# A change to a kernel

A Trainium2 kernel in raw Bass. Each change is traced through the code before it is run; then its result is given, and at the end why.

## The inputs

From the reference program:

~~~python
kernel_name = 'mk_recurrent_d1_jaxref_r8_9c4b99'
~~~

The reference program's inputs, by name, type and shape:

~~~text
L0_attn_u: float32 [2, 1024, 512]
L0_attn_Lambda_ri: float32 [64, 2]
L0_attn_p_ri: float32 [64, 2]
L0_attn_q_ri: float32 [64, 2]
L0_attn_Vc_ri: float32 [64, 64, 2]
L0_attn_Ct_ri: float32 [1, 64, 2]
L0_attn_Bp: float32 [64, 1]
L0_attn_D: float32 [1]
L0_attn_log_step: float32 [1]
L0_ffn_w1: float32 [1376, 512]
L0_ffn_w3: float32 [1376, 512]
L0_ffn_w2: float32 [512, 1376]
L0_ffn_lora_A1: float32 [16, 512]
L0_ffn_lora_B1: float32 [1376, 16]
L0_ffn_lora_A3: float32 [16, 512]
L0_ffn_lora_B3: float32 [1376, 16]
L0_ffn_lora_A2: float32 [16, 1376]
L0_ffn_lora_B2: float32 [512, 16]
~~~

## The kernel

This version passes the check below. Parts that the changes do not touch are left out, as marked.

~~~python
from contextlib import ExitStack
import numpy as np
import concourse.bass as bass
from concourse import mybir
ALU = mybir.AluOpType
ACT = mybir.ActivationFunctionType
AXIS = mybir.AxisListType
F32 = mybir.dt.float32
F32R = mybir.dt.float32r
P = 128
D = 512
HID = 1376
R = 16
LORA_SCALE = 2.0
ROWS = 2048
NS = 64
BLK = 512
NBLK = ROWS // BLK
RT = BLK // P
DC = D // P
HT = (HID + P - 1) // P
EPS = 1e-5
COS, MASK, SIGN, MINUS_HALF, EULER, MINUS_ONE, EPSILON, EYE = 0, 8, 10, 11, 13, 14, 18, 24
MINUS_LOG_STEP, TWO_OVER_STEP, MINUS_RE, MINUS_IM = 0, 1, 2, 3
def hs(j):
    return min(P, HID - j * P)
PAIRED_FROM = 3
def group(t):
    if t < PAIRED_FROM:
        return t, hs(t)
    t0 = t - (t - PAIRED_FROM) % 2
    return t0, hs(t0) + hs(t0 + 1)
def group_end(t):
    return t if t < PAIRED_FROM else group(t)[0] + 1
def part_chunks(t):
    if t < PAIRED_FROM:
        return range(DC)
    h = t - group(t)[0]
    return range(h * DC // 2, (h + 1) * DC // 2)
def part_cols(t):
    return len(part_chunks(t)) * group(t)[1]
LINE = 256
def tile_units(t0):
    return -(-group(t0)[1] * 4 // LINE) * LINE // 4
JOINT = HT - 2
LAST = HID - (HT - 1) * P
APART = P // 2
SHARED = LAST - APART
JOINT_COLS = 2 * group(JOINT)[1]
JOINT_HI = {1: 0, 3: P + LAST}
JOINT_GATE, JOINT_LAST, JOINT_UP = (0, 2 * P + 2 * P), (P, 3 * P + 2 * P), (2 * P, 4 * P + 2 * P)
JOINT_APART = 3 * P
def up_units():
    tail = np.arange(JOINT * P, HID)
    return np.concatenate([np.arange(JOINT * P), tail[P + APART:], tail[:P], tail[P:P + APART]])
def w13_starts():
    at, top = {}, 0
    for t0 in sorted({group(t)[0] for t in range(HT)}):
        if t0 == JOINT:
            at[1, t0] = top
            top += DC * 2 * JOINT_COLS * 4
            continue
        for kind in (1, 3):
            at[kind, t0] = top
            top += 2 * DC * tile_units(t0) * 4
    return at, top
W13_AT, W13_BYTES = w13_starts()
PART_AT = [sum(part_cols(u) for u in range(t)) for t in range(HT)]
EARLY_TILES, EARLY_UNITS = 2, slice(2 * P, 5 * P)
WIDE = EARLY_UNITS.stop - EARLY_UNITS.start
REST = HID - EARLY_UNITS.stop
EARLY_ST, EARLY_MV = 2 * D + EARLY_TILES * P, D + 2 * WIDE
LATE_ST, LATE_MV = HID - EARLY_TILES * P, 2 * REST
EARLY_COLS = EARLY_ST + EARLY_MV
LORA_COLS = EARLY_COLS + LATE_ST + LATE_MV
STACK_PARTS = ((0, EARLY_ST), (EARLY_ST, EARLY_COLS), (EARLY_COLS, EARLY_COLS + LATE_ST), (EARLY_COLS + LATE_ST, LORA_COLS))
def a_col(kind, n):
    if kind == 2:
        return 2 * D + n * P if n < EARLY_TILES else EARLY_COLS + (n - EARLY_TILES) * P
    return (0 if kind == 1 else D) + n * P
def b_col(kind, t0):
    if kind == 2:
        return EARLY_ST
    other = 0 if kind == 1 else 1
    if t0 * P < EARLY_UNITS.stop:
        return EARLY_ST + D + other * WIDE + t0 * P - EARLY_UNITS.start
    return EARLY_COLS + LATE_ST + other * REST + t0 * P - EARLY_UNITS.stop
FIRST_COLS = {1: 2 * D, 3: 2 * D + 2 * P}
LORA_FIRST = 2 * D + 4 * P
LANES_EARLY, LANES = EARLY_COLS * R // P, LORA_COLS * R // P
STACK = ((1, 0), (0, 1), (0, 0))
STACK_STEP = P // R
FACTORS_BY_DVE = 832
PLAIN = {1: 1, 3: 1, 2: -1}
A_FIRST = {1: 0, 3: D}
FOLD_FIRST = [(1, 0), (3, 0), (1, 1), (3, 1)]
def folds(place, j):
    if j == 0 or j == HT - 1:
        return []
    if j == 1:
        return {"gate": [(2, 0), (1, 2)], "up": [(3, 2), (1, 3)], "down": [(2, 1)]}[place]
    if j == 2:
        return {"gate": [(1, 4)], "up": [(3, 3), (3, 4)], "down": [(2, 2)]}[place]
    if place == "down":
        return [(2, j)] if j < HT - 2 else [(2, HT - 2), (2, HT - 1)]
    return [(1 if place == "gate" else 3, j + 2)] if j < HT - 2 else []
FOLDS = FOLD_FIRST + [f for j in range(HT) for p in ("gate", "up", "down") for f in folds(p, j)]
FOLD_NO = {f: n for n, f in enumerate(FOLDS)}
POOL_LO = [(1, 3), (3, 3), (3, 4)]
DVE_LO = [f for f in FOLDS if f not in POOL_LO]
NORM_AT_FIRST = {(HT - 1, "up"): (0,), (HT - 1, "down"): (1,), "out": (2, 3)}
SPLIT_AT_FIRST = {(HT - 1, "down"): (0,), "out": (1, 2, 3)}
NORM_AT = {(5, "down"): (0,), (6, "down"): (1,), (7, "down"): (2,), (8, "down"): (3,), "out": ()}
SPLIT_AT = {(6, "down"): (0,), (7, "down"): (1,), (8, "down"): (2,), (9, "down"): (3,), "out": ()}
MOMENTS_AT_FIRST = {(4, "down"): (0,), (5, "down"): (1,), (6, "down"): (2, 3)}
MOMENTS_AT = {(r, "down"): (r,) for r in range(RT)}
RECIPROCAL_AT = [(2, "down"), (3, "down")]
KAPPA_AT = (4, "down")
K_PRODUCTS_AT = {(7, "gate"): (0, 1, 2), (7, "up"): (3,)}
K_SUMS_AT = {(7, "up"): slice(0, 2), (8, "gate"): slice(2, 4)}
TOEPLITZ_AT, TOEPLITZ_LO_AT = (9, "down"), (10, "gate")
K_PARTS = D // P
MIX_AT = {(3, "gate"): (0,), (5, "gate"): (1,), (6, "gate"): (2,), (7, "gate"): (3,)}
PAIRS = ((0, 1), (0, 2), (1, 2))
PAIR_AT, PAIR_LO_AT = {(4, "gate"): 0, (5, "gate"): 1, (7, "gate"): 2}, {(4, "up"): 0, (5, "up"): 1, (7, "up"): 2}
PRODUCTS_AT = {2: ((0, 0), (1, 1)), 4: ((0, 1),), 5: ((2, 2),), 6: ((0, 2),)}
PRODUCTS = 5
def spare_uses():
    uses = [("fold", f) for f in FOLD_FIRST]
    for j in range(HT):
        for place in ("gate", "up", "down"):
            uses += [("fold", f) for f in folds(place, j)]
            if (j, place) == KAPPA_AT:
                uses.append(("kappa",))
    return uses
def spare_table():
    table, count = {}, [0, 0]
    for n, use in enumerate(spare_uses()):
        table[use] = (n % 2, count[n % 2])
        count[n % 2] += 1
    for c in (0, 1):
        table["conv", 0, c] = (c, count[c])
    return table
SPARE = spare_table()
def spare(b, use, first):
    if first:
        return SPARE[use]
    bank, n = SPARE["conv", 0, use[2]]
    return bank, n + b
def s4_constants():
    L = D
# ... lines 152 to 160 left out
    powers = np.tile([-0.5, -0.5, np.e, -1.0, -1.0, -1.0, -1.0, EPS, EPS], (P, 1))
# ... lines 162 to 168 left out
def build(nc, x, xT, w1, w3, w2, lora, lora_early, lora_late, s4_lanes, s4_vc, s4_bp, s4_scalars, trig, lanes, dft, outT):
    ctx = ExitStack()
    with ctx:
        base = (nc.sbuf_base + 63) // 64 * 64
        def at(name, shape, off, dt=F32):
            return nc.alloc_sbuf_tensor_at(name, shape, dt, offset=base + off)
        top = [0]
        def put(name, shape, dt=F32, line=32):
            off = (top[0] + line - 1) // line * line
            top[0] = off + int(np.prod(shape[1:])) * 4
            return at(name, shape, off, dt)
# ... lines 180 to 251 left out
        k_row = nc.dram_tensor("k_row", [1, P + D], F32, kind="Internal")
        k_dram = nc.dram_tensor("k_scratch", [P, P + D], F32, kind="Internal")
        coef_dram = nc.dram_tensor("coef_scratch", [D], F32, kind="Internal")
        scales_dram = nc.dram_tensor("scales_scratch", [2, BLK], F32, kind="Internal")
        def bank(name):
            return ctx.enter_context(nc.psum_tensor(name, [P, BLK], F32))
# ... lines 258 to 261 left out
        OUT_ORDER, LAST_ORDER = (3, 2, 1, 0), (3, 0, 1, 2)
        HALVES = (slice(0, BLK // 2), slice(BLK // 2, BLK))
        last_halves = (conv[LAST_ORDER[3]], f[LAST_ORDER[0]])
        def sem(name):
            return ctx.enter_context(nc.semaphore(name))
# ... lines 267 to 272 left out
        s4_in, trig_in, bvec_in, dft_in = sem("s4_in"), sem("trig_in"), sem("bvec_in"), sem("dft_in")
        res0_in, res_in = sem("res0_in"), sem("res_in")
        scale_rows_in, tz_in = sem("scale_rows_in"), sem("tz_in")
        out_done, scales_stored, k_stored = sem("out_done"), sem("scales_stored"), sem("k_stored")
        stats_done, stats_seen, moments_ready = sem("stats_done"), sem("stats_seen"), sem("moments_ready")
        eps_added, rstd_ready, shift_step, shift_ready = map(sem, ("eps_added", "rstd_ready", "shift_step", "shift_ready"))
        first_eps, first_rstd, first_shift = sem("first_eps"), sem("first_rstd"), sem("first_shift")
        half_set, factors_dve, factors_pool = sem("half_set"), sem("factors_dve"), sem("factors_pool")
        xn_ready, xt_turned = sem("xn_ready"), sem("xt_turned")
        scaled, normed = sem("scaled"), sem("normed")
        xhi_done, xlo_done = sem("xhi_done"), sem("xlo_done")
        fold_ready, fold_added, whi_done = sem("fold_ready"), sem("fold_added"), sem("whi_done")
        wlo_done, wlo_pool = sem("wlo_done"), sem("wlo_pool")
        spread_hi, spread_lo = sem("spread_hi"), sem("spread_lo")
        spare_free = [sem("spare_free0"), sem("spare_free1")]
        h1_ready, h3_ready, silu_done, g_done = map(sem, ("h1_ready", "h3_ready", "silu_done", "g_done"))
        ghi_done, glo_done, g_used = map(sem, ("ghi_done", "glo_done", "g_used"))
        shared_moved, apart_moved, ups_added = sem("shared_moved"), sem("apart_moved"), sem("ups_added")
        g_cleared, table_loaded = sem("g_cleared"), sem("table_loaded")
        conv_ready, f_ready, gate_done, conv_used, res_done = map(
            sem, ("conv_ready", "f_ready", "gate_done", "conv_used", "res_done"))
        small_ready, den_ready, mag_ready, inv_ready, res_ready = map(
            sem, ("small_ready", "den_ready", "mag_ready", "inv_ready", "res_ready"))
        v_ready, kappa_ready, kappa_copied, coef_ready = map(sem, ("v_ready", "kappa_ready", "kappa_copied", "coef_ready"))
        coef_stored, coef_row_in = sem("coef_stored"), sem("coef_row_in")
        k_products, k_summed, k_done, k_spread = map(sem, ("k_products", "k_summed", "k_done", "k_spread"))
        tz_hi, tz_lo = sem("tz_hi"), sem("tz_lo")
        s4_step = sem("s4_step")
        pads_cleared = sem("pads_cleared")
        tsum_added, tsum_hi, tsum_done = sem("tsum_added"), sem("tsum_hi"), sem("tsum_done")
        prod_ready, mix_step, mix_done = sem("prod_ready"), sem("mix_step"), sem("mix_done")
        pair_step, pair_cast, pair_ready = sem("pair_step"), sem("pair_cast"), sem("pair_ready")
        joint = w13[:, W13_AT[1, JOINT] // 4:W13_BYTES // 4].rearrange("p (c u) -> p c u", c=DC)
        def joint_lows(j):
            c0, c1 = part_chunks(j)[0], part_chunks(j)[-1] + 1
            n = SHARED + P
            return [(joint[:, c0:c1, JOINT_LAST[1] + LAST:JOINT_LAST[1] + LAST + n], slice(0, n),
                     joint[:, c0:c1, JOINT_HI[3]:JOINT_HI[3] + n]),
                    (joint[:, c0:c1, JOINT_APART + APART:JOINT_APART + P], slice(n, n + APART),
                     joint[:, c0:c1, JOINT_APART:JOINT_APART + APART])]
        def w13_tile(kind, j, hl):
            t0 = group(j)[0]
            if t0 == JOINT:
                s = (JOINT_GATE if kind == 1 else JOINT_UP)[hl]
                return joint[:, :, s:s + P]
            n = DC * tile_units(t0)
            s = W13_AT[kind, t0] // 4 + hl * n
            u = (j - t0) * P
            return w13[:, s:s + n].rearrange("p (c u) -> p c u", c=DC)[:, :, u:u + P]
        def folded(kind, j, hl):
            if kind == 2:
                return w2f[0:hs(j), j, hl, :]
            t0, units = group(j)
            chunks = part_chunks(j)
            if t0 == JOINT:
                s = JOINT_HI[kind] if hl == 0 else JOINT_GATE[1]
                return joint[:, chunks[0]:chunks[-1] + 1, s:s + units]
            n = DC * tile_units(t0)
            s = W13_AT[kind, t0] // 4 + hl * n
            return w13[:, s:s + n].rearrange("p (c u) -> p c u", c=DC)[:, chunks[0]:chunks[-1] + 1, 0:units]
        def raw_slot(kind, j):
            return (kind - 1) * 2 + j % 2
        def raw_tile(kind, j):
            s = raw_slot(kind, j)
            if kind == 2:
                return raw[0:hs(j), s, :]
            return raw[:, s, 0:part_cols(j)].rearrange("p (c u) -> p c u", u=group(j)[1])
        def fold_cols(kind, j):
            return D if kind == 2 else part_cols(j)
        def wait_split(eng, kind, j):
            if (kind, j) in POOL_LO:
                eng.wait_ge(wlo_pool, POOL_LO.index((kind, j)) + 1)
            else:
                eng.wait_ge(wlo_done, DVE_LO.index((kind, j)) + 1)
        def resid(par, c):
            return xres[:, bass.ds(par * half_res + c * BLK, BLK)]
        def stack_rows(n, part):
            cols = slice(*STACK_PARTS[part])
            return lst[n:P:STACK_STEP, cols].bitcast(F32).rearrange("r (k c) -> r k c", k=P // R)
        def spread_part(hl, part):
            c0, c1 = STACK_PARTS[part]
            return spread_hl[:, hl, c0 * R // P:c1 * R // P].bitcast(F32)
        def gate_last(n):
            return gate[:, n, :] if n < 2 else rows_next[:, n - 2, :]
        def row_tile(b, r):
            if isinstance(b, int) and b < 2:
                return (xn, rows_1)[b][:, r, :]
            return rows_next[:, r % 2, :]
        def wait_residual(eng, b):
            if isinstance(b, int) and b == 0:
                eng.wait_ge(res0_in, 16)
            else:
                eng.wait_ge(res_in, 16 * b)
        def wait_group(eng, kind, j):
            for t in range(group(j)[0], group_end(j) + 1):
                wait_split(eng, kind, t)
        block = ctx.enter_context(nc.Block())
        @block.sync
        def _(sync):
            def load_rows(b, pair):
                src = x[bass.ds(b * BLK, BLK), :].rearrange("(p r) d -> p r d", r=RT)[:, 2 * pair:2 * pair + 2, :]
                if isinstance(b, int) and b < 2:
                    dst = rows_1[:, 2 * pair:2 * pair + 2, :]
                else:
                    sync.wait_ge(stats_done, b * RT + 2 * pair)
                    dst = rows_next[:, :, :]
                sync.dma_start(dst, src).then_inc(rows_in[pair], 16)
            def store_scales(b):
                sync.wait_ge(shift_ready, b * (RT // 2))
                sync.dma_start(scales_dram[:, :].rearrange("k (p r) -> p k r", r=RT), scales[:, :, :]) \
                    .then_inc(scales_stored, 16)
            def spread_scales(b):
                sync.wait_ge(scales_stored, 16 * b)
                row = bass.AP(tensor=scales_dram, offset=0, ap=[[0, P], [BLK, 2], [1, BLK]])
                sync.dma_start(scale_rows[:, :, :], row).then_inc(scale_rows_in, 16)
            def load_raw(kind, j):
                if j >= 2:
                    wait_split(sync, kind, j - 2)
                if kind == 2:
                    src = w2[j * P:j * P + hs(j), :]
                else:
                    src = (w1 if kind == 1 else w3)[:, PART_AT[j]:PART_AT[j] + part_cols(j)]
                s = raw_slot(kind, j)
                dst = raw[0:hs(j), s, :] if kind == 2 else raw[:, s, 0:part_cols(j)]
                sync.dma_start(dst, src).then_inc(raw_in[s], 16)
            def load_residual(b, par):
                dst = xres[:, bass.ds(par * half_res, DC * BLK)].rearrange("p (c r) -> p c r", c=DC)
                src = xT[:, :, bass.ds(b * BLK, BLK)]
                sync.dma_start(dst, src).then_inc(res0_in if isinstance(b, int) and b == 0 else res_in, 16)
            def store(b, par):
                for n, c in enumerate(OUT_ORDER):
                    sync.wait_ge(res_done, b * DC + n + 1)
                    sync.dma_start(outT[c * P:(c + 1) * P, bass.ds(b * BLK, BLK)], resid(par, c)).then_inc(out_done, 16)
            def load_tile(r):
                sync.dma_start(xn[:, r, :], x[r * P:(r + 1) * P, :]).then_inc(x_in[r], 16)
            load_tile(0)
            sync.wait_ge(factors_dve, 1)
            sync.wait_ge(factors_pool, 1)
            sync.dma_start(lr[0:P:STACK_STEP, :], lora).then_inc(lora_in, 16)
            sync.dma_start(lane_c[:, :], lanes).then_inc(const_in, 16)
            load_raw(1, 0)
            load_tile(3)
            load_raw(3, 0)
            sync.dma_start(spread[:, 0:LANES_EARLY], lora_early).then_inc(spread_in, 16)
            for kind, j in FOLD_FIRST[2:] + [(2, 0)]:
                load_raw(kind, j)
            sync.dma_start(lane_d[:, :], s4_lanes).then_inc(s4_in, 16)
            sync.dma_start(scal[:, :], s4_scalars.to_broadcast([P, 2])).then_inc(s4_in, 16)
            sync.dma_start(bp_sb[:, :], s4_bp.to_broadcast([P, NS])).then_inc(bvec_in, 16)
            sync.dma_start(vc_sb[:, :, :], s4_vc).then_inc(bvec_in, 16)
            sync.dma_start(spread[:, LANES_EARLY:LANES], lora_late).then_inc(late_in, 16)
            sync.wait_ge(spread_lo, 1)
            sync.wait_ge(stack_cleared, 2)
            for n, (st, _) in enumerate(STACK):
                sync.dma_start(stack_rows(n, 0), spread_part(st, 0)).then_inc(early_st_in, 16)
            early = [(1, 2), (3, 2), (1, 3), (2, 1), (3, 3)]
            for kind, j in early[:2]:
                load_raw(kind, j)
            sync.dma_start(trig_sb[:, :, :].rearrange("p a l -> p (a l)"), trig.to_broadcast([P, 2 * D])) \
                .then_inc(trig_in, 16)
            for kind, j in early[2:]:
                load_raw(kind, j)
            later = [f_ for f_ in FOLDS[len(FOLD_FIRST):] if f_ not in early + [(2, 0)]]
            for kind, j in later[:6]:
                load_raw(kind, j)
            load_rows(1, 0)
            load_rows(1, 1)
            for kind, j in later[6:14]:
                load_raw(kind, j)
            sync.dma_start(dft_sb[:, :, :], dft).then_inc(dft_in, 16)
            for kind, j in later[14:17]:
                load_raw(kind, j)
            sync.wait_ge(xt_turned, RT)
            load_residual(1, 1)
            for kind, j in later[17:]:
                load_raw(kind, j)
            store_scales(1)
            sync.wait_ge(fold_ready, len(FOLDS))
            spread_scales(1)
            load_residual(0, 0)
            store(0, 0)
            with sync.Fori(1, NBLK - 1) as b:
                load_rows(b + 1, 0)
                sync.wait_ge(out_done, b * (DC * 16))
                load_residual(b + 1, (b + 1) % 2)
                load_rows(b + 1, 1)
                store_scales(b + 1)
                spread_scales(b + 1)
                store(b, b % 2)
            b, par = NBLK - 1, (NBLK - 1) % 2
            parts = [(c, slice(0, BLK)) for c in LAST_ORDER[:3]] + [(LAST_ORDER[3], cols) for cols in HALVES]
            for i, (c, cols) in enumerate(parts):
                sync.wait_ge(res_done, b * DC + i + 1)
                sync.dma_start(outT[c * P:(c + 1) * P, b * BLK + cols.start:b * BLK + cols.stop], resid(par, c)[:, cols]) \
                    .then_inc(out_done, 16)
            sync.wait_ge(out_done, (NBLK * DC + 1) * 16)
        @block.scalar
        def _(act):
            def fold_hi(kind, j):
                act.wait_ge(fold_added, FOLD_NO[kind, j] + 1)
                if (kind, j) == (1, rows_tile):
                    act.wait_ge(stats_done, 2 * RT)
                nc.scalar.copy(folded(kind, j, 0), raw_tile(kind, j)).then_inc(whi_done, 1)
            def rows_hi(r):
                act.wait_ge(xt_turned, r + 1)
                nc.scalar.copy(xt[:, 0, 0, :, r * P:(r + 1) * P],
                               f[r][:, :].rearrange("p (c u) -> p c u", c=DC)).then_inc(xhi_done, 1)
            def next_hi(b, c, par):
                act.wait_ge(normed, (b - 1) * DC + c + 1)
                nc.scalar.copy(xt[:, par, 0, c, :], xnt[:, par, 1, c, :]).then_inc(xhi_done, 1)
            def hidden(b, j):
                t = b * HT + j
                act.wait_ge(h1_ready, t + 1)
                if not (isinstance(b, int) and t == 0):
                    act.wait_ge(glo_done, t)
                if j == HT - 1:
                    nc.scalar.activation(g[0:LAST, :], h1[0:LAST, :], ACT.Silu).then_inc(silu_done, 1)
                    if not isinstance(b, int) or b > 0:
                        act.wait_ge(g_done, b * HT)
                    nc.scalar.copy(ups[APART:LAST, :], h1[LAST:P, :]).then_inc(shared_moved, 1)
                    return
                nc.scalar.activation(g[:, :], h1[:, :], ACT.Silu).then_inc(silu_done, 1)
            def move_apart(b):
                act.wait_ge(h3_ready, b * HT + HT)
                nc.scalar.copy(ups[0:APART, :], h3[APART:P, :]).then_inc(apart_moved, 1)
            def hidden_hi(b, j):
                t = b * HT + j
                if j == HT - 1:
                    move_apart(b)
                act.wait_ge(g_done, t + 1)
                if j > 0:
                    act.wait_ge(g_used, b * (HT - 1) + j)
                elif not isinstance(b, int) or b > 0:
                    act.wait_ge(f_ready, b * DC)
                nc.scalar.copy(ghl[:, 0, :], g[:, :]).then_inc(ghi_done, 1)
            def spread_cast(landed, lanes_):
                act.wait_ge(landed, 16)
                nc.scalar.copy(spread_hl[:, 0, lanes_], spread[:, lanes_]).then_inc(spread_hi, 1)
            def rows_norm(r):
                act.wait_ge(first_shift, r + 1)
                nc.scalar.activation(xn[:, r, :], xn[:, r, :], ACT.Identity, bias=scales[:, 1, r:r + 1],
                                     scale=scales[:, 0, r:r + 1]).then_inc(xn_ready, 1)
            def last_gate(b):
                act.wait_ge(res_done, b * DC)
                for n, c in enumerate(LAST_ORDER):
                    act.wait_ge(f_ready, b * DC + n + 1)
                    nc.scalar.activation(gate_last(n), f[c][:, :], ACT.Silu).then_inc(gate_done, 1)
            def out_gate(b):
                for n, c in enumerate(OUT_ORDER):
                    e = b * DC + n
                    act.wait_ge(f_ready, e + 1)
                    if n >= 2 or not isinstance(b, int) or b > 0:
                        act.wait_ge(res_done, e - 1)
                    nc.scalar.activation(gate[:, n % 2, :], f[c][:, :], ACT.Silu).then_inc(gate_done, 1)
            def pair_high(b, k):
                act.wait_ge(pair_step, 9 * b - 9 + 3 * k + 3)
                nc.scalar.copy(pair_hi[:, :], pair_f[:, :]).then_inc(pair_cast, 1)
            def mid_gate(b):
                for n, c in enumerate(OUT_ORDER):
                    e = b * DC + n
                    act.wait_ge(f_ready, e + 1)
                    act.wait_ge(res_done, e - 1)
                    nc.scalar.activation(scale_rows[:, n % 2, :], f[c][:, :], ACT.Silu).then_inc(gate_done, 1)
            def body(b, par_next, first, last):
                mid = not first and not last
                norm_at = NORM_AT_FIRST if first else NORM_AT
                for j in range(HT):
                    for place in ("gate", "up", "down"):
                        if place == "gate" and not (first and j == 0):
                            hidden(b, j)
                        if mid and (j, place) in PAIR_AT:
                            if PAIR_AT[j, place] == 0:
                                act.wait_ge(tsum_done, 2)
# ... lines 546 to 551 left out
                        for c in () if last else norm_at.get((j, place), ()):
                            next_hi(b + 1, c, par_next)
                        if first and (j, place) == (1, "gate"):
                            act.wait_ge(trig_in, 16)
                            act.wait_ge(small_ready, 1)
                            for out, trig_row, n in ((den_re, 1, MINUS_RE), (den_im, 1, MINUS_IM), (res, 0, TWO_OVER_STEP)):
                                nc.scalar.activation(out[:, :], trig_sb[:, trig_row, :], ACT.Identity,
                                                     scale=small[:, n:n + 1]).then_inc(den_ready, 1)
                        if first and (j, place) == KAPPA_AT:
                            act.wait_ge(kappa_ready, 1)
                            nc.scalar.copy(kap[:, :, :], sp[SPARE[("kappa",)][0]][:, 0:32].rearrange("p (c k) -> p c k", c=4)) \
                                .then_inc(kappa_copied, 1)
                            act.wait_ge(kappa_copied, 1)
                            act.sem_inc(spare_free[SPARE[("kappa",)][0]], 1)
                        if first and (j, place) == TOEPLITZ_AT:
                            act.wait_ge(tz_in, 16)
                            nc.scalar.copy(tzs[:, 0, :], tz[:, :]).then_inc(tz_hi, 1)
# ... lines 569 to 604 left out
        def _(dve):
# ... lines 606 to 619 left out
            def fold_lo(kind, j):
                if (kind, j) in POOL_LO:
                    return
                dve.wait_ge(whi_done, FOLD_NO[kind, j] + 1)
                if kind == 3 and j >= JOINT:
                    for part, (low, units, high) in enumerate(joint_lows(j)):
                        ins = nc.vector.tensor_tensor(low, raw_tile(kind, j)[:, :, units], high.bitcast(F32), ALU.subtract)
                    ins.then_inc(wlo_done, 1)
                    return
                nc.vector.tensor_tensor(folded(kind, j, 1), raw_tile(kind, j), folded(kind, j, 0).bitcast(F32),
                                        ALU.subtract).then_inc(wlo_done, 1)
            def rows_moments(b, r):
                i = b * RT + r
                if isinstance(b, int) and b == 0:
                    dve.wait_ge(x_in[r], 16)
                else:
                    dve.wait_ge(rows_in[r // 2], 16 * b)
                nc.vector.bn_stats(stats[:, r % 2, :], row_tile(b, r)).then_inc(stats_done, 1)
                dve.wait_ge(stats_done, i + 1)
                dve.sem_inc(stats_seen, 1)
                nc.vector.bn_aggr(moments[:, r, :], stats[:, r % 2, :]).then_inc(moments_ready, 1)
            def rows_first(r):
                rows_moments(0, r)
                dve.wait_ge(moments_ready, r + 1)
                nc.vector.tensor_scalar(scales[:, 0, r:r + 1], moments[:, r, 1:2], EPS, None, ALU.add).then_inc(first_eps, 1)
            def rows_lo(r):
                dve.wait_ge(xhi_done, r + 1)
                nc.vector.tensor_tensor(xt[:, 0, 1, :, r * P:(r + 1) * P],
                                        f[r][:, :].rearrange("p (c u) -> p c u", c=DC),
                                        xt[:, 0, 0, :, r * P:(r + 1) * P].bitcast(F32),
                                        ALU.subtract).then_inc(xlo_done, 1)
            def spread_rest(n, lanes_):
                dve.wait_ge(spread_hi, n)
                nc.vector.tensor_tensor(spread_hl[:, 1, lanes_], spread[:, lanes_], spread_hl[:, 0, lanes_].bitcast(F32),
                                        ALU.subtract).then_inc(spread_lo, 1)
            def next_shift(b, c, par):
                dve.wait_ge(scaled, (b - 1) * DC + c + 1)
                part = xnt[:, par, 1, c, :]
                nc.vector.tensor_tensor(part, part, scale_rows[:, 1, :], ALU.add).then_inc(normed, 1)
            def next_lo(b, c, par):
                dve.wait_ge(xhi_done, b * DC + c + 1)
                nc.vector.tensor_tensor(xt[:, par, 1, c, :], xnt[:, par, 1, c, :],
                                        xt[:, par, 0, c, :].bitcast(F32), ALU.subtract).then_inc(xlo_done, 1)
            def hidden_mul(b, j):
                t = b * HT + j
                dve.wait_ge(silu_done, t + 1)
                dve.wait_ge(h3_ready, t + 1)
                if j == HT - 1:
                    dve.wait_ge(shared_moved, b + 1)
                    dve.wait_ge(apart_moved, b + 1)
                    nc.vector.tensor_tensor(ups[0:APART, :], ups[0:APART, :], h3[0:APART, :], ALU.add).then_inc(ups_added, 1)
                    dve.wait_ge(ups_added, b + 1)
                    nc.vector.tensor_tensor(g[0:LAST, :], g[0:LAST, :], ups[:, :], ALU.mult).then_inc(g_done, 1)
                    return
                nc.vector.tensor_tensor(g[:, :], g[:, :], h3[:, :], ALU.mult).then_inc(g_done, 1)
            def hidden_lo(b, j):
                t = b * HT + j
                dve.wait_ge(ghi_done, t + 1)
                nc.vector.tensor_tensor(ghl[:, 1, :], g[:, :], ghl[:, 0, :].bitcast(F32),
                                        ALU.subtract).then_inc(glo_done, 1)
            def last_sum(b, par):
                steps = [(n, conv[c], slice(0, BLK)) for n, c in enumerate(LAST_ORDER[:3])]
                steps += [(3, out, cols) for out, cols in zip(last_halves, HALVES)]
                wait_residual(dve, b)
                for i, (n, out, cols) in enumerate(steps):
                    part = gate_last(n)[:, cols]
                    dve.wait_ge(gate_done, b * DC + n + 1)
                    dve.wait_ge(conv_ready, DC + i + 1)
                    nc.vector.tensor_tensor(part, part, out[:, cols], ALU.mult).then_inc(conv_used, 1)
                    dve.wait_ge(conv_used, b * DC + i + 1)
                    sum_ = resid(par, LAST_ORDER[n])[:, cols]
                    nc.vector.tensor_tensor(sum_, sum_, part, ALU.add).then_inc(res_done, 1)
            def pair_sum(b, par, k):
                lo, hi = [[xt[:, par, hl, c, :].bitcast(F32) for c in PAIRS[k]] for hl in (1, 0)]
                n = 9 * b - 9 + 3 * k
                whole = pair_f[:, :]
                nc.vector.tensor_tensor(whole, lo[0], lo[1], ALU.add).then_inc(pair_step, 1)
                dve.wait_ge(pair_step, n + 1)
                nc.vector.tensor_tensor(whole, whole, hi[0], ALU.add).then_inc(pair_step, 1)
                dve.wait_ge(pair_step, n + 2)
                nc.vector.tensor_tensor(whole, whole, hi[1], ALU.add).then_inc(pair_step, 1)
            def pair_low(b, k):
                dve.wait_ge(pair_cast, 3 * b - 3 + k + 1)
                nc.vector.tensor_tensor(pair_lo[:, :], pair_f[:, :], pair_hi[:, :].bitcast(F32), ALU.subtract) \
                    .then_inc(pair_ready, 1)
# ... lines 705 to 725 left out
            def mid_sum(b, par):
# ... lines 727 to 729 left out
                sums = {3: less, 2: y2, 1: y1, 0: sp[0][:, :]}
                for n, c in enumerate(OUT_ORDER):
                    e = b * DC + n
                    part = scale_rows[:, n % 2, :]
# ... lines 734 to 736 left out
                    if c < 2:
                        dve.sem_inc(spare_free[c], 1)
                    nc.vector.tensor_tensor(resid(par, c), resid(par, c), part, ALU.add).then_inc(res_done, 1)
            def out_sum(b, par):
                for n, c in enumerate(OUT_ORDER):
                    e = b * DC + n
                    dve.wait_ge(gate_done, e + 1)
# ... lines 744 to 749 left out
                    wait_residual(dve, b)
                    nc.vector.tensor_tensor(resid(par, c), resid(par, c), gate[:, n % 2, :], ALU.add) \
                        .then_inc(res_done, 1)
            def body(b, par, par_next, first, last):
                norm_at = NORM_AT_FIRST if first else NORM_AT
                split_at = SPLIT_AT_FIRST if first else SPLIT_AT
                moments_at = MOMENTS_AT_FIRST if first else MOMENTS_AT
                mid = not first and not last
                late = []
                for j in range(HT):
                    for place in ("gate", "up", "down"):
                        if mid:
                            for stage in MIX_AT.get((j, place), ()):
                                mix(b, stage)
                            if (j, place) in PAIR_AT:
                                pair_sum(b, par, PAIR_AT[j, place])
                        if place == "up" and not (first and j == 0):
                            hidden_mul(b, j)
                        if first:
# ... lines 769 to 775 left out
                            late = now[-1:]
                        if first and (j, place) in K_SUMS_AT:
                            parts = K_SUMS_AT[j, place]
                            dve.wait_ge(k_products, parts.stop)
                            nc.vector.tensor_reduce(kcol[:, parts], dft_sb[:, parts, :], AXIS.X, ALU.add).then_inc(k_summed, 1)
                        if first and (j, place) in K_PRODUCTS_AT:
                            dve.wait_ge(dft_in, 16)
                            dve.wait_ge(coef_row_in, 16)
# ... lines 784 to 786 left out
                        if place == "up":
                            hidden_lo(b, j)
                        if mid and (j, place) in PAIR_LO_AT:
                            pair_low(b, PAIR_LO_AT[j, place])
                        if first and (j, place) in RECIPROCAL_AT:
                            n = RECIPROCAL_AT.index((j, place))
                            dve.wait_ge(mag_ready, 1)
# ... lines 794 to 799 left out
                        for r in () if last else moments_at.get((j, place), ()):
                            rows_moments(b + 1, r)
                        if first and (j, place) == TOEPLITZ_LO_AT:
                            dve.wait_ge(tz_hi, 1)
                            nc.vector.tensor_tensor(tzs[:, 1, :], tz[:, :], tzs[:, 0, :].bitcast(F32), ALU.subtract) \
# ... lines 805 to 841 left out
        def _(pe):
            def take(b, use, first):
                bk, n = spare(b, use, first)
                if not isinstance(n, int) or n > 0:
                    pe.wait_ge(spare_free[bk], n)
                return sp[bk]
            def fold(kind, j):
# ... lines 849 to 859 left out
                else:
                    t0, units = group(j)
                    for n, c in enumerate(part_chunks(j)):
                        a, bc = (A_FIRST[kind] + c * P, FIRST_COLS[kind] + t0 * P) if plain else (a_col(kind, c), b_col(kind, t0))
                        mm = pe.matmul(bankt[:, n * units:(n + 1) * units], fac[:, a:a + P], fac[:, bc:bc + units],
                                       start=True, stop=True)
                mm.then_inc(fold_ready, 1)
            def turn_rows(r):
                pe.wait_ge(xn_ready, r + 1)
                for c in range(DC):
                    mm = pe.transpose(f[r][:, c * P:(c + 1) * P], xn[:, r, c * P:(c + 1) * P], lane_c[:, EYE:EYE + P])
                mm.then_inc(xt_turned, 1)
            def three(out, w, m, start, stop):
                pe.matmul(out, w[1], m[0], start=start, stop=False)
                pe.matmul(out, w[0], m[1], start=False, stop=False)
                return pe.matmul(out, w[0], m[0], start=False, stop=stop)
            def hidden(b, par, j, kind, out, rows=slice(0, BLK)):
                for c in range(DC):
                    if j == 0 and kind == 1 and not (isinstance(b, int) and b == 0):
                        pe.wait_ge(xlo_done, b * DC + c + 1)
                    mm = three(out[:, rows], [w13_tile(kind, j, hl)[:, c, :] for hl in (0, 1)],
                               [xt[:, par, hl, c, rows] for hl in (0, 1)], c == 0, c == DC - 1)
                return mm
            def hidden_last(b, par):
                for c in range(DC):
                    mm = three(h1[:, :], [joint[:, c, s:s + P] for s in JOINT_LAST],
                               [xt[:, par, hl, c, :] for hl in (0, 1)], c == 0, c == DC - 1)
                mm.then_inc(h1_ready, 1)
            def hidden_apart(b, par):
                for c in range(DC):
                    for hl in (1, 0):
                        mm = pe.matmul(h3[:, :], joint[:, c, JOINT_APART:JOINT_APART + P], xt[:, par, hl, c, :],
                                       start=(c == 0 and hl == 1), stop=(c == DC - 1 and hl == 0))
                mm.then_inc(h3_ready, 1)
            def keep_busy(n):
                for _ in range(n):
                    pe.matmul(h1[:, 0:P], g[:, 0:P], g[:, 0:P], start=True, stop=True)
# ... lines 897 to 924 left out
            def down_wait(b, j):
                t = b * HT + j
                pe.wait_ge(ghi_done, t + 1)
                pe.wait_ge(glo_done, t + 1)
                if j == 0 and (not isinstance(b, int) or b > 0):
                    pe.wait_ge(gate_done, b * DC)
            def down_chunk(j, c):
                return three(f[c][:, :], [w2f[:, j, hl, c * P:(c + 1) * P] for hl in (0, 1)],
                             [ghl[:, hl, :] for hl in (0, 1)], j == 0, j == HT - 1)
            def down(b, j):
                down_wait(b, j)
                for c in range(DC):
                    mm = down_chunk(j, c)
                mm.then_inc(g_used, 1)
# ... lines 939 to 952 left out
            def lag(d):
                return [tzs[:, hl, d * P:(d + 1) * P] for hl in (0, 1)]
            def single(b, par, d, out):
                return three(out, lag(d), [xt[:, par, hl, d, :] for hl in (0, 1)], True, True)
            def paired(b, k, out, start, stop):
                pe.wait_ge(pair_ready, 3 * b - 3 + k + 1)
                t = [t12_hi[:, :], t12_lo[:, :]] if k == 2 else [tsum[:, hl, k, :] for hl in (0, 1)]
                return three(out, t, [pair_hi[:, :], pair_lo[:, :]], start, stop)
# ... lines 961 to 975 left out
            def last_product(b, par):
                pe.wait_ge(mix_done, PRODUCTS * b - PRODUCTS + 4)
                three(sp[1][:, :], lag(3), [xt[:, par, hl, 0, :] for hl in (0, 1)], True, False)
                three(sp[1][:, :], lag(0), [xt[:, par, hl, 3, :] for hl in (0, 1)], False, False)
                paired(b, 2, sp[1][:, :], False, True).then_inc(prod_ready, 1)
            def convolve_halves(b, par, c_out):
                pe.wait_ge(g_done, b * HT + HT)
                pe.wait_ge(gate_done, b * DC + 1)
                for out, cols in zip(last_halves, HALVES):
                    for c in range(c_out + 1):
                        s = (c_out - c) * P
                        mm = three(out[:, cols], [tzs[:, hl, s:s + P] for hl in (0, 1)],
                                   [xt[:, par, hl, c, cols] for hl in (0, 1)], c == 0, c == c_out)
                    mm.then_inc(conv_ready, 1)
            def extras(j, place):
                for kind, t in folds(place, j):
                    fold(kind, t)
                if (j, place) == KAPPA_AT:
                    bankt = take(0, ("kappa",), True)
                    pe.wait_ge(res_ready, 2)
                    pe.wait_ge(v_ready, 1)
                    for c in range(4):
                        mm = pe.matmul(bankt[:, 8 * c:8 * c + 8], res[:, c * P:(c + 1) * P], vmat[:, :],
                                       start=True, stop=True)
                    mm.then_inc(kappa_ready, 1)
            def body(b, par, first, last):
                if first:
                    start()
                for j in range(1 if first else 0, HT):
                    t = b * HT + j
                    if first:
                        wait_group(pe, 1, j)
                    if j > 0:
                        pe.wait_ge(silu_done, t)
                    else:
                        pe.wait_ge(conv_used, 1)
                    if j == HT - 1:
                        hidden_last(b, par)
                    else:
                        hidden(b, par, j, 1, h1).then_inc(h1_ready, 1)
                    if first:
                        extras(j, "gate")
                    if first:
                        wait_group(pe, 3, j)
                    if j > 0:
                        pe.wait_ge(g_done, t)
                    else:
                        pe.wait_ge(conv_used, 2)
                    if j == HT - 1:
                        hidden_apart(b, par)
                    else:
                        hidden(b, par, j, 3, h3).then_inc(h3_ready, 1)
                    if first:
                        extras(j, "up")
                    if j > 0:
                        if first:
                            wait_split(pe, 2, j - 1)
                        down(b, j - 1)
                    if first:
                        extras(j, "down")
                    elif not last:
                        products(b, par, j)
                if first:
                    pe.wait_ge(tz_lo, 1)
                    wait_split(pe, 2, HT - 1)
                    pe.wait_ge(pads_cleared, 1)
                if last:
                    convolve(b, par, LAST_ORDER[0], first)
                    down_wait(b, HT - 1)
                    for c in LAST_ORDER:
                        down_chunk(HT - 1, c).then_inc(f_ready, 1)
                    for c in LAST_ORDER[1:3]:
                        convolve(b, par, c, first)
                    convolve_halves(b, par, LAST_ORDER[3])
                    return
                if not first:
                    last_product(b, par)
                    down_wait(b, HT - 1)
                    for c in OUT_ORDER:
                        down_chunk(HT - 1, c).then_inc(f_ready, 1)
                    return
                for n, c in enumerate(OUT_ORDER):
                    if n < DC - 1:
                        convolve(b, par, c, first)
                    if n == 0:
                        down_wait(b, HT - 1)
                    down_chunk(HT - 1, c).then_inc(f_ready, 1)
                    if n == DC - 1:
                        convolve(b, par, c, first)
            body(0, 0, True, False)
            with pe.Fori(1, NBLK - 1) as b:
                body(b, b % 2, False, False)
            body(NBLK - 1, (NBLK - 1) % 2, False, True)
        @block.gpsimd
        def _(pool):
            steps = [0]
            def then(ins):
                steps[0] += 1
                ins.then_inc(s4_step, 1)
                pool.wait_ge(s4_step, steps[0])
            def ts(out, a, scalar, op):
                return nc.gpsimd.tensor_scalar(out, a, scalar, None, op)
            def tt(out, a, c, op):
                return nc.gpsimd.tensor_tensor(out, a, c, op)
            def rows_rstd(b, r):
                two, n = slice(r, r + 2), (b - 1) * (RT // 2) + r // 2 + 1
                pool.wait_ge(moments_ready, b * RT + r + 2)
                tt(scales[:, 0, two], moments[:, two, 1], lane_c[:, EPSILON:EPSILON + 2], ALU.add).then_inc(eps_added, 1)
                pool.wait_ge(eps_added, n)
                tt(scales[:, 0, two], scales[:, 0, two], lane_c[:, MINUS_HALF:MINUS_HALF + 2], ALU.pow) \
                    .then_inc(rstd_ready, 1)
                pool.wait_ge(rstd_ready, n)
                tt(scales[:, 1, two], moments[:, two, 0], scales[:, 0, two], ALU.mult).then_inc(shift_step, 1)
                pool.wait_ge(shift_step, n)
                tt(scales[:, 1, two], scales[:, 1, two], lane_c[:, MINUS_ONE:MINUS_ONE + 2], ALU.mult) \
                    .then_inc(shift_ready, 1)
            def next_scale(b, par):
                pool.wait_ge(scale_rows_in, 16 * b)
                pool.wait_ge(res_in, 16 * b)
                for c in range(DC):
                    tt(xnt[:, par, 1, c, :], resid(par, c), scale_rows[:, 0, :], ALU.mult).then_inc(scaled, 1)
            nc.gpsimd.memset(g[:, 0:P], 0.0).then_inc(g_cleared, 1)
            pool.wait_ge(g_cleared, 1)
            nc.gpsimd.memset(lr[:, FACTORS_BY_DVE:LORA_FIRST], 0.0).then_inc(factors_pool, 1)
            pool.wait_ge(factors_pool, 1)
            nc.gpsimd.memset(lst[:, EARLY_COLS:LORA_COLS].bitcast(F32), 0.0).then_inc(stack_cleared, 1)
            nc.gpsimd.memset(half[:, :], -0.5).then_inc(half_set, 1)
            pool.wait_ge(half_set, 1)
            for r in range(RT):
                pool.wait_ge(first_eps, r + 1)
                tt(scales[:, 0, r:r + 1], scales[:, 0, r:r + 1], half[:, :], ALU.pow).then_inc(first_rstd, 1)
                pool.wait_ge(first_rstd, r + 1)
                nc.gpsimd.tensor_scalar(scales[:, 1, r:r + 1], moments[:, r, 0:1], scales[:, 0, r:r + 1], -1.0,
                                        ALU.mult, ALU.mult).then_inc(first_shift, 1)
                pool.wait_ge(first_shift, r + 1)
            pool.wait_ge(const_in, 16)
            def fold_lo(kind, j):
                pool.wait_ge(whi_done, FOLD_NO[kind, j] + 1)
                tt(folded(kind, j, 1), raw_tile(kind, j), folded(kind, j, 0).bitcast(F32), ALU.subtract) \
                    .then_inc(wlo_pool, 1)
                pool.wait_ge(wlo_pool, POOL_LO.index((kind, j)) + 1)
            pool.wait_ge(spread_lo, 1)
            pool.wait_ge(stack_cleared, 2)
            for n, (_, mv) in enumerate(STACK):
                pool.dma_start(stack_rows(n, 1), spread_part(mv, 1)).then_inc(early_mv_in, 16)
            pool.wait_ge(s4_in, 16 * 2)
            then(ts(small[:, MINUS_LOG_STEP:MINUS_LOG_STEP + 1], scal[:, 1:2], -1.0, ALU.mult))
            then(tt(small[:, TWO_OVER_STEP:TWO_OVER_STEP + 1], lane_c[:, EULER:EULER + 1],
                    small[:, MINUS_LOG_STEP:MINUS_LOG_STEP + 1], ALU.pow))
            then(ts(small[:, TWO_OVER_STEP:TWO_OVER_STEP + 1], small[:, TWO_OVER_STEP:TWO_OVER_STEP + 1], 2.0, ALU.mult))
            then(ts(small[:, MINUS_RE:MINUS_IM + 1], lane_d[:, 0:2], -1.0, ALU.mult))
            pool.sem_inc(small_ready, 1)
            pool.wait_ge(spread_lo, 2)
            for n, (st, mv) in enumerate(STACK):
                pool.dma_start(stack_rows(n, 2), spread_part(st, 2)).then_inc(late_stack_in, 16)
                pool.dma_start(stack_rows(n, 3), spread_part(mv, 3)).then_inc(late_stack_in, 16)
            then(ts(vtmp[:, 0:1], lane_d[:, 3:4], lane_c[:, SIGN:SIGN + 1], ALU.mult))
            then(ts(vtmp[:, 1:2], lane_d[:, 5:6], lane_c[:, SIGN:SIGN + 1], ALU.mult))
            pool.wait_ge(bvec_in, 32)
            for c in range(2):
                then(tt(bprod[:, c, :], vc_sb[:, c, :], bp_sb[:, :], ALU.mult))
            n = NS // 2
            while n > 1:
                then(tt(bprod[:, :, 0:n], bprod[:, :, 0:n], bprod[:, :, n:2 * n], ALU.add))
                n //= 2
            then(tt(bvec[:, :], bprod[:, :, 0], bprod[:, :, 1], ALU.add))
            pool.wait_ge(den_ready, 3)
            then(tt(den_im[:, :], den_im[:, :], res[:, :], ALU.add))
            then(tt(mag[:, :], den_re[:, :], den_re[:, :], ALU.mult))
            then(tt(res[:, :], den_im[:, :], den_im[:, :], ALU.mult))
            tt(mag[:, :], mag[:, :], res[:, :], ALU.add).then_inc(mag_ready, 1)
            for kind, j in POOL_LO:
                fold_lo(kind, j)
            v = vmat[:, :].rearrange("p (k r) -> p k r", r=2)
            for ui, (ua, ub) in enumerate([(lane_d[:, 4:5], vtmp[:, 1:2]), (lane_d[:, 2:3], vtmp[:, 0:1])]):
                for wi, (wre, wim) in enumerate([(bvec[:, 0:1], bvec[:, 1:2]), (lane_d[:, 6:7], lane_d[:, 7:8])]):
                    k = 2 * ui + wi
                    then(tt(vtmp[:, 4:5], ua, wre, ALU.mult))
                    then(tt(vtmp[:, 5:6], ub, wim, ALU.mult))
                    then(tt(v[:, k, 0:1], vtmp[:, 4:5], vtmp[:, 5:6], ALU.add))
                    then(tt(vtmp[:, 6:7], ua, wim, ALU.mult))
                    then(tt(vtmp[:, 7:8], ub, wre, ALU.mult))
                    then(tt(v[:, k, 1:2], vtmp[:, 6:7], vtmp[:, 7:8], ALU.subtract))
            ts(vmat[:, :], vmat[:, :], lane_c[:, SIGN:SIGN + 1], ALU.mult).then_inc(v_ready, 1)
            pool.wait_ge(v_ready, 1)
            then(nc.gpsimd.memset(zeros[:, :], 0.0))
            pool.dma_start(k_row[:, 0:P], zeros[:, :]).then_inc(k_stored, 16)
            pool.wait_ge(inv_ready, len(RECIPROCAL_AT))
            tt(res[0:NS, :], den_re[0:NS, :], mag[0:NS, :], ALU.mult).then_inc(res_ready, 1)
            pool.wait_ge(res_ready, 1)
            tt(res[NS:P, :], den_im[NS:P, :], mag[NS:P, :], ALU.mult).then_inc(res_ready, 1)
            pool.wait_ge(res_ready, 2)
            pool.wait_ge(kappa_copied, 1)
            k00, k01, k10, k11 = [kap[:, :, 2 * k:2 * k + 2] for k in range(4)]
            k10_turned = kap[:, :, 5:3:-1]
            cosl = lane_c[:, COS:COS + 8].rearrange("p (c r) -> p c r", r=2)
            top, den_, u, w, out = [cplx[:, i, :, :] for i in range(5)]
            re, im = (lambda z: z[:, :, 0]), (lambda z: z[:, :, 1])
            then(tt(u, k01, k10, ALU.mult))
            then(tt(w, k01, k10_turned, ALU.mult))
            then(tt(re(top), re(u), im(u), ALU.subtract))
            then(tt(im(top), re(w), im(w), ALU.add))
            then(tt(top, top, cosl, ALU.mult))
            then(tt(den_, k11, cosl, ALU.mult))
            then(ts(re(den_), re(den_), 1.0, ALU.add))
            then(tt(u, den_, den_, ALU.mult))
            then(tt(norm[:, :], re(u), im(u), ALU.add))
            then(tt(norm[:, :], norm[:, :], lane_c[:, MINUS_ONE:MINUS_ONE + 4], ALU.pow))
            then(tt(re(den_), re(den_), norm[:, :], ALU.mult))
# ... lines 1185 to 1231 left out
def kernel(L0_attn_u, L0_attn_Lambda_ri, L0_attn_p_ri, L0_attn_q_ri, L0_attn_Vc_ri, L0_attn_Ct_ri, L0_attn_Bp,
# ... lines 1233 to 1239 left out
    def turned_tiles(w):
        wt = _np.asarray(w).T.reshape(DC, P, HID)
        parts = [wt[part_chunks(t)[0]:part_chunks(t)[-1] + 1, :, group(t)[0] * P:group(t)[0] * P + group(t)[1]]
                 for t in range(HT)]
        return _np.concatenate([p_.transpose(1, 0, 2).reshape(P, -1) for p_ in parts], axis=1)
# ... lines 1245 to 1263 left out
    arrays = {
        "x": c(x), "xT": c(x.T.reshape(DC, P, ROWS).transpose(1, 0, 2)),
        "w1": c(turned_tiles(L0_ffn_w1)), "w3": c(turned_tiles(_np.asarray(L0_ffn_w3)[up])), "w2": c(_np.asarray(L0_ffn_w2).T),
        "lora": _np.concatenate([a1, a3, b1.T[:, :2 * P], b3.T[:, :2 * P]], axis=1),
# ... lines 1268 to 1274 left out
    args = [nc.dram_tensor(f"{k}_dram", a.shape, _mybir.dt.from_np(a.dtype), kind="ExternalInput").ap()
            for k, a in arrays.items()]
    args.append(nc.dram_tensor("outT_dram", (D, ROWS), F32, kind="ExternalOutput").ap())
# ... lines 1278 to 1281 left out
~~~

## The check

Each version is built for the chip and then run in the instruction-level simulator with its race detector on. The run must end, and the outputs must be finite and agree with the reference within bounds. A version can fail by a data race, a semaphore race, a deadlock, NaN or inf, wrong values, a read of memory that it has not written, or a refusal by the build. The simulator fills memory that was never written with NaN and refuses most reads of bytes that still belong to an earlier tile.

## Change 1, to the kernel above

~~~diff
--- before.py
+++ after.py
@@ -362,7 +362,7 @@
             if isinstance(b, int) and b == 0:
                 eng.wait_ge(res0_in, 16)
             else:
-                eng.wait_ge(res_in, 16 * b)
+                eng.wait_ge(res_in, 16 * b + 16 * (DC - 1))
         def wait_group(eng, kind, j):
             for t in range(group(j)[0], group_end(j) + 1):
                 wait_split(eng, kind, t)
@@ -399,6 +399,8 @@
                 dst = xres[:, bass.ds(par * half_res, DC * BLK)].rearrange("p (c r) -> p c r", c=DC)
                 src = xT[:, :, bass.ds(b * BLK, BLK)]
                 sync.dma_start(dst, src).then_inc(res0_in if isinstance(b, int) and b == 0 else res_in, 16)
+            def load_residual_part(c):
+                sync.dma_start(resid(1, c), xT[:, c, BLK:2 * BLK]).then_inc(res_in, 16)
             def store(b, par):
                 for n, c in enumerate(OUT_ORDER):
                     sync.wait_ge(res_done, b * DC + n + 1)
@@ -443,9 +445,10 @@
             for kind, j in later[14:17]:
                 load_raw(kind, j)
             sync.wait_ge(xt_turned, RT)
-            load_residual(1, 1)
-            for kind, j in later[17:]:
+            for n, (kind, j) in enumerate(later[17:]):
                 load_raw(kind, j)
+                if n % 2 == 0 and n < 2 * DC:
+                    load_residual_part(n // 2)
             store_scales(1)
             sync.wait_ge(fold_ready, len(FOLDS))
             spread_scales(1)
@@ -1091,7 +1094,7 @@
                     .then_inc(shift_ready, 1)
             def next_scale(b, par):
                 pool.wait_ge(scale_rows_in, 16 * b)
-                pool.wait_ge(res_in, 16 * b)
+                pool.wait_ge(res_in, 16 * b + 16 * (DC - 1))
                 for c in range(DC):
                     tt(xnt[:, par, 1, c, :], resid(par, c), scale_rows[:, 0, :], ALU.mult).then_inc(scaled, 1)
             nc.gpsimd.memset(g[:, 0:P], 0.0).then_inc(g_cleared, 1)
~~~

### Trace

1. Hunks in order.
   - `wait_residual`: for b other than 0 the threshold goes from `16 * b` to `16 * b + 16 * (DC - 1)`, on `res_in`.
   - A new `load_residual_part(c)`: sync DMA of `xT[:, c, BLK:2 * BLK]` into `resid(1, c)`, +16 on `res_in`.
   - Sync preamble: `load_residual(1, 1)` is gone; inside the loop over `later[17:]` a part is issued when `n % 2 == 0 and n < 2 * DC`.
   - `next_scale` (pool): the same new threshold on `res_in`.

2. The new DMA's shape. `DC = 512 // 128 = 4`, `BLK = 512`. The host array xT is (P, DC, ROWS), so the source is [128, 512]. `resid(1, c)` is `xres[:, half_res + c*512 : +512]`, also [128, 512], fp32 on both sides. This is the part that the old rearranged `load_residual(1, 1)` wrote for that c. It is a plain SBUF load on SP, so nothing is illegal.

3. Is the new write ordered after earlier users of that memory? The old load stood behind `sync.wait_ge(xt_turned, RT)`. That wait still precedes the loop, and the parts are issued later than the old load was. Closed.

4. How many parts does the loop issue? `HT = (1376 + 127) // 128 = 11`, and FOLDS lists 3 * 11 = 33 entries:
   - FOLD_FIRST: 4.
   - j=1: (2,0), (1,2), (3,2), (1,3), (2,1), so 5.
   - j=2: (1,4), (3,3), (3,4), (2,2), so 4.
   - j=3..8: (1,j+2), (3,j+2), (2,j), so 18.
   - j=9: (2,9), (2,10), so 2.

   The sum is 33. `later` drops the first 4, the five of `early`, and (2,0), leaving 23. Its index 0..2 is (1,4), (3,4), (2,2); index 3..20 is j=3..8; index 21 and 22 are (2,9) and (2,10).

5. `later[17:]` is therefore 6 entries: (2,7), (1,10), (3,10), (2,8), (2,9), (2,10). Trips:
   - n=0: part 0.
   - n=1: none.
   - n=2: part 1.
   - n=3: none.
   - n=4: part 2.
   - n=5: none, and the loop ends.

   Part 3 would need n=6. Only three parts are issued, so `res_in` reaches 48, and `resid(1, 3)` is never loaded.

6. What does the first consumer need? `next_scale(1, 1)` on pool waits `res_in >= 16*1 + 16*3 = 64`. Can another increment supply the missing 16? `load_residual(0, 0)` increments `res0_in`, not `res_in`. The remaining source is `load_residual(b + 1, ...)` in sync's Fori; at b=1 it would bring the count to exactly 64, which would let stale or unwritten `resid(1, 3)` be read. Is that load reachable first?

7. On sync, ahead of it stand `store(0, 0)`, whose waits are `res_done` 1..4, and `sync.wait_ge(out_done, b * (DC * 16))`, that is 64. So block 0's outputs must all be summed and stored before `res_in` can go past 48.

8. Can block 0 finish without `next_scale(1, 1)`? `NORM_AT_FIRST` has `(HT - 1, "up"): (0,)`. In ACT's body, `for c in () if last else norm_at.get((j, place), ()): next_hi(b + 1, c, par_next)` runs at j=10, place "up", with `act.wait_ge(normed, (1 - 1) * 4 + 0 + 1)`, i.e. `normed >= 1`. `normed` comes from DVE's `next_shift`, which waits `scaled >= 1`, and `scaled` comes only from `next_scale`, after its `res_in` wait.

9. ACT's block-0 output gate (`out_gate`) waits `f_ready`. PE raises that after `down_wait(0, 10)`, which needs `ghi_done` 11, produced by ACT's `hidden_hi` for j=10. So the gates cannot precede ACT's j=10 part of the loop. The omitted tail of ACT's body hides the call itself, but the "out" entry `(2, 3)` marks a place after the j loop. With ACT stopped at `normed >= 1`, `gate_done` gets no output gate, DVE's `out_sum` gets no `gate_done`, and `res_done` stays 0.

10. The cycle: pool waits `res_in` 64 (has 48); DVE waits `scaled`; ACT waits `normed`; sync waits `res_done` 1 in `store(0, 0)`; the missing `res_in` increment sits behind sync. No timing alters this, since every count is fixed by program order.

11. Would the thresholds be right with four parts? At b=1, 64; at b=2, 64+16=80=32+48; at b=3, 96=48+48. The formula is consistent, so only the part count is wrong. The unwritten `resid(1, 3)` would be a second fault, but no reader passes its wait.

12. Race check before the stall: the three parts share one semaphore. The Trainium skill's DMA page warns that in-flight DMAs sharing a semaphore can satisfy partial thresholds, but the only waits are on the total, which is never met. No earlier fault is seen.

13. Ranking: the stall on `res_in` at 48 against 64 is certain on every schedule, and it comes before any read of the missing part. The forecast is a deadlock during block 0's last hidden tile.

Verdict before the run: it deadlocks (chance of passing: 2 in 100).

### Result

The version deadlocked.

~~~text
DeadlockException: Deadlock detected!
simulate(): machine quiescent with 27 timeline(s) still parked — deadlock:
  core 0 I-1186: parked on SemWait { wait: SyncWait { sync_type: semaphore, id: 146, ant_name: Some("scaled"), wait_mode: sem_ge_imm, wait_value: Some(1), wait_reg: None }, receive_overhead_ns: 7 }
  core 0 I-199: parked on SemWait { wait: SyncWait { sync_type: semaphore, id: 175, ant_name: Some("res_done"), wait_mode: sem_ge_imm, wait_value: Some(1), wait_reg: None }, receive_overhead_ns: 0 }
  core 0 I-3653: parked on SemWait { wait: SyncWait { sync_type: semaphore, id: 125, ant_name: Some("res_in"), wait_mode: sem_ge_imm, wait_value: Some(64), wait_reg: None }, receive_overhead_ns: 35 }
[cut]
~~~

## Trying a fix

Step 5 found it: `n % 2 == 0` over six entries issues three parts. The message shows `res_in` parked at wait value 64, `scaled` and `res_done` at 1, the cycle of step 10. A repair must issue part 3; `n < DC` does so and keeps the interleaving.

~~~diff
--- before.py
+++ after.py
@@ -448,6 +448,6 @@
             for n, (kind, j) in enumerate(later[17:]):
                 load_raw(kind, j)
-                if n % 2 == 0 and n < 2 * DC:
-                    load_residual_part(n // 2)
+                if n < DC:
+                    load_residual_part(n)
             store_scales(1)
             sync.wait_ge(fold_ready, len(FOLDS))
~~~

Parts 0 to 3 now follow the first four of six raw loads, so `res_in` reaches 64 and `next_scale` can start. Later blocks count 80 and 96, as their waits ask. The four DMAs write disjoint columns, and the block 2 load comes behind block 0's stores, hence behind the 64. A left-out wait on `res_in` with the old count is the remaining risk, a small one. Chance of passing: 92 in 100.

The patched version passed the check.

The run confirms that four parts carry the program past the stall and that the outputs agree; the patched version was not run on a chip. The patch cures the fault. It gives up the spacing of one part per two raw loads: parts now follow four consecutive ones. Keeping the old condition and issuing `load_residual_part(3)` after the loop would also supply the count, at the price of the last part coming later.

## Why change 1 failed

The deciding rule comes from the code: a `wait_ge` needs as many increments able to arrive ahead of it as its threshold counts. Before the change, one unconditional `load_residual(1, 1)` supplied the whole count that block 1 waited for, whatever the length of `later[17:]`. A chip would hang as well (not run): the Trainium skill's page on debugging hangs names an unsatisfiable set of semaphore waits as a cause.

The trace in hindsight. The forecast of a deadlock was right. Steps 4 to 6 decided it, and the recount agrees with them. Steps 8 and 9 leaned on left-out lines for where DVE calls `next_shift` and ACT calls its output gate; the parked waits on `scaled` and `res_done` fit that reading. The printed part of the message does not show ACT's wait on `normed`, so that link of step 10's cycle rests on the code. Step 11's formula holds with four parts. The second fault it named, the unloaded `resid(1, 3)`, is absent from the patched version, which issues part 3.

To carry over. When one DMA is split into parts issued from inside another loop, count that loop's real trips against the condition that issues the parts, and compare the total increment with the new threshold. Check also whether the missing increment's next source sits behind work that needs that threshold.
